# A change to a kernel

A Trainium2 kernel in raw Bass. Each change is traced through the code before it is run; then its result is given, and at the end why.

## The inputs

From the reference program:

~~~python
kernel_name = 'mk_adaln_d2_jaxref_r8_8f4403'
~~~

The reference program's inputs, by name, type and shape:

~~~text
L0_attn_x: float32 [2, 1024, 128]
L0_attn_w_qkv: float32 [384, 128]
L0_attn_w_proj: float32 [128, 128]
L0_attn_b_proj: float32 [128]
L0_attn_lambda_q1: float32 [4]
L0_attn_lambda_k1: float32 [4]
L0_attn_lambda_q2: float32 [4]
L0_attn_lambda_k2: float32 [4]
L0_attn_sub_norm_w: float32 [8]
L0_ffn_Wqkv: float32 [6, 128, 3072]
L0_ffn_q_scale: float32 [6, 64]
L0_ffn_k_scale: float32 [6, 64]
L0_ffn_Wo: float32 [6, 1024, 128]
L0_ffn_ln_g: float32 [6, 128]
L0_ffn_ln_b: float32 [6, 128]
L0_ffn_W1: float32 [6, 128, 682]
L0_ffn_b1: float32 [6, 682]
L0_ffn_W2: float32 [6, 341, 128]
L0_ffn_b2: float32 [6, 128]
L0_c: float32 [2, 128]
L0_wmod: float32 [128, 768]
L1_attn_Wq: float32 [128, 1024]
L1_attn_Wk: float32 [128, 1024]
L1_attn_Wv: float32 [128, 1024]
L1_attn_Wo: float32 [1024, 128]
L1_attn_bo: float32 [128]
L1_ffn_router_indices: int32 [256, 2]
L1_ffn_routing_weights: float32 [256, 8]
L1_ffn_gate_up_proj: float32 [8, 128, 256]
L1_ffn_gate_up_proj_bias: float32 [8, 256]
L1_ffn_down_proj: float32 [8, 128, 128]
L1_ffn_down_proj_bias: float32 [8, 128]
L1_c: float32 [2, 128]
L1_wmod: float32 [128, 768]
~~~

## The kernel

This version passes the check below. Parts that the changes do not touch are left out, as marked.

~~~python
from contextlib import ExitStack
import numpy as np
import concourse.bass as bass
from concourse import mybir
ALU = mybir.AluOpType
ACT = mybir.ActivationFunctionType
AX = mybir.AxisListType
F32 = mybir.dt.float32
BF16 = mybir.dt.bfloat16
I32 = mybir.dt.int32
ds = bass.ds
P = 128
D = 128
BATCHES, N = 2, 1024
TILES_PER_BATCH = N // P
TILES = BATCHES * TILES_PER_BATCH
# ... lines 17 to 19 left out
INNER = HEADS_B * DH
# ... lines 21 to 24 left out
GROUP = 512
GROUPS = BATCHES * N // GROUP
HEADS_A, HD_A = 16, 4
VD_A = 2 * HD_A
# ... lines 29 to 32 left out
SHRINK = 2.0 ** -10
CLIP_A = 2.0 ** 66
OVERFLOW_A = 2.0 ** 128 * SHRINK ** 2 / VD_A
# ... lines 36 to 42 left out
EXPERTS = 8
# ... lines 44 to 48 left out
def rotary_constants():
# ... lines 50 to 56 left out
    scale = base[None, :] ** power[:, None]
    scale = np.concatenate([scale, scale], -1).astype(np.float32)
    cos, sin = np.cos(freqs), np.sin(freqs)
    sin[:, :DH // 2] *= -1
    inv = np.float32(1.0) / scale
# ... lines 62 to 66 left out
    before = np.where(k >= a, 0.0, -1e30)
# ... lines 68 to 72 left out
def group_column(n):
    return (n // 2) * (N + 1) + 1 + (n % 2) * GROUP
def layer_norm(nc, tag, res, src, dst, scale, shift, groups, width, eps, update=None):
    mean_mat, ident = res["mean_mat"], res["ident"]
    chunks = width // P
    with nc.cleanup_on_exit(), ExitStack() as ctx:
        def sb(name, shape, dt=F32):
            return ctx.enter_context(nc.sbuf_tensor(tag + name, shape, dt))
        def sem(name):
            return nc.alloc_semaphore(tag + name)
        centred = [sb(f"centred{i}", [P, width]) for i in range(2)]
        square = [sb(f"square{i}", [P, width]) for i in range(2)]
        sd = [sb(f"sd{i}", [P, chunks]) for i in range(2)]
        inv_sd = [sb(f"inv_sd{i}", [P, chunks]) for i in range(2)]
        normed = [sb(f"normed{i}", [P, width]) for i in range(2)]
# ... lines 88 to 91 left out
        mean_ready = sem("mean_ready")
# ... lines 93 to 98 left out
        normed_ready = sem("normed_ready")
# ... lines 100 to 131 left out
        def _(dve):
# ... lines 133 to 139 left out
            def centre(n):
                at = groups[n][0]
# ... lines 142 to 159 left out
def load_and_modulate(nc, res, x_in, consts_in, c_in, wmod_in):
    x, ident, mod = res["x"], res["ident"], res["mod"]
    with nc.cleanup_on_exit(), ExitStack() as ctx:
        def sb(name, shape, dt=F32):
            return ctx.enter_context(nc.sbuf_tensor("p_" + name, shape, dt))
        def sem(name):
            return nc.alloc_semaphore("p_" + name)
# ... lines 167 to 232 left out
        def _(dve):
            dve.wait_ge(set_up, 8)
            for n in range(GROUPS):
                dve.wait_ge(turned, n + 1)
                at = group_column(n)
                dve.tensor_copy(x[:, at:at + GROUP], ps_x[n % 2][:]).then_inc(held, 1)
            dve.wait_ge(consts_loaded, 64)
            dve.tensor_copy(res["band"][:], band[:]).then_inc(steps, 1)
            dve.tensor_copy(res["ident_b"][:], ident[:]).then_inc(steps, 1)
# ... lines 242 to 244 left out
            dve.tensor_copy(mod[:], raw[:]).then_inc(steps, 1)
            gates = raw[:, :, 2::3, :]
            dve.tensor_scalar(negative[:], gates, -1.0, None, ALU.mult).then_inc(steps, 1)
            dve.tensor_scalar(sign[:], gates, 0.0, 2.0, ALU.is_ge, ALU.mult).then_inc(steps, 1)
            dve.wait_ge(steps, 6)
            dve.tensor_scalar(mod[:, :, 1::3, :], raw[:, :, 1::3, :], 1.0, None, ALU.add).then_inc(steps, 1)
# ... lines 251 to 254 left out
            dve.scalar_tensor_tensor(out=mod[:, :, 2::3, :], in0=sign[:], scalar=-1.0, in1=size[:], op0=ALU.add, op1=ALU.mult).then_inc(steps, 1)
def project_maps(nc, res, h, ins):
    ident = res["ident"]
    terms_q, terms_k, v_aug = res["terms_q"], res["terms_k"], res["v_aug"]
    with nc.cleanup_on_exit(), ExitStack() as ctx:
        def sb(name, shape, dt=F32):
            return ctx.enter_context(nc.sbuf_tensor("q_" + name, shape, dt))
        def sem(name):
            return nc.alloc_semaphore("q_" + name)
# ... lines 264 to 272 left out
        ps_w = ctx.enter_context(nc.psum_tensor("q_ps_w", [P, 4, D], F32))
        ps_qk = [ctx.enter_context(nc.psum_tensor(f"q_ps_qk{i}", [P, GROUP], F32)) for i in range(2)]
        ps_v = [ctx.enter_context(nc.psum_tensor(f"q_ps_v{i}", [P, 4, D], F32)) for i in range(2)]
# ... lines 276 to 290 left out
        block = ctx.enter_context(nc.Block())
        @block.sync
        def _(sp):
            sp.dma_start(w_rows[:, 0:3, :], ins["L0_attn_w_qkv"].rearrange("(a p) n -> p a n", p=P)).then_inc(loaded, 16)
            sp.dma_start(w_rows[:, 3, :], ins["L0_attn_w_proj"]).then_inc(loaded, 16)
            for i, name in enumerate(("q1", "k1", "q2", "k2")):
                sp.dma_start(lam_in[:, i, :], ins["L0_attn_lambda_" + name].rearrange("(o n) -> o n", o=1).to_broadcast([P, HD_A])).then_inc(small_loaded, 16)
            for h_ in range(HEADS_A):
                sp.dma_start(norm_w[VD_A * h_:VD_A * h_ + VD_A, :], ins["L0_attn_sub_norm_w"].rearrange("(p o) -> p o", o=1)).then_inc(small_loaded, 16)
# ... lines 300 to 313 left out
        def _(pe):
            pe.wait_ge(loaded, 32)
            for i in range(4):
                last_mm = pe.transpose(ps_w[:, i, :], w_rows[:, i, :], ident[:])
            last_mm.then_inc(w_turned, 1)
            pe.wait_ge(w_held, 1)
            for i in range(2):
                for n in range(GROUPS):
# ... lines 322 to 324 left out
                    at = group_column(n)
                    pe.matmul(ps_qk[G % 2][:], w_t[:, i, :], h[:, at:at + GROUP], start=True, stop=True).then_inc(qk_ready, 1)
            for n in range(GROUPS):
                if n >= 2:
                    pe.wait_ge(v_held, n - 1)
                for c in range(4):
                    at = group_column(n) + P * c
                    last_mm = pe.matmul(ps_v[n % 2][:, c, :], h[:, at:at + P], w_t[:, 2, :], start=True, stop=True)
                last_mm.then_inc(v_ready, 1)
        @block.scalar
        def _(act):
            for G in range(2 * GROUPS):
# ... lines 337 to 339 left out
                act.activation(split["hi"][i][:, cols], ps_qk[G % 2][:], ACT.Copy).then_inc(hi_ready, 1)
                act.wait_ge(rest_ready, G + 1)
                act.activation(split["mid"][i][:, cols], rest[G % 2][:], ACT.Copy).then_inc(mid_ready, 1)
            act.wait_ge(ones_set, 1)
            for n in range(GROUPS):
                act.wait_ge(v_ready, n + 1)
                act.activation(v_aug[:, 4 * n:4 * n + 4, :, 0:VD_A], ps_v[n % 2][:].rearrange("p c (h e) -> p c h e", e=VD_A), ACT.Copy).then_inc(v_held, 1)
# ... lines 347 to 349 left out
        def _(dve):
# ... lines 351 to 358 left out
                dve.tensor_tensor(rest[G % 2][:], ps_qk[G % 2][:], split["hi"][i][:, cols], ALU.subtract).then_inc(rest_ready, 1)
                dve.wait_ge(mid_ready, G + 1)
                dve.tensor_tensor(split["lo"][i][:, cols], rest[G % 2][:], split["mid"][i][:, cols], ALU.subtract).then_inc(lo_ready, 1)
            dve.wait_ge(small_loaded, 16 * (4 + HEADS_A + 1))
            dve.tensor_tensor(lam_products[:], lam_in[:, 0::2, :], lam_in[:, 1::2, :], ALU.mult).then_inc(lam_steps, 1)
            dve.wait_ge(lam_steps, 1)
            dve.tensor_reduce(lam_sums[:], lam_products[:], AX.X, ALU.add).then_inc(lam_steps, 1)
            dve.wait_ge(exps_ready, 1)
            dve.tensor_tensor(res["minus_lam"][:], lam_exps[:, 1:2], lam_exps[:, 0:1], ALU.subtract).then_inc(lam_steps, 1)
            dve.wait_ge(lam_steps, 3)
            dve.tensor_scalar(res["minus_lam"][:], res["minus_lam"][:], -LAMBDA_INIT, None, ALU.add).then_inc(lam_steps, 1)
            dve.tensor_scalar(res["w_proj"][:], ps_w[:, 3, :], norm_w[:, 0:1], (1.0 - LAMBDA_INIT) * SHRINK, ALU.mult, ALU.mult).then_inc(lam_steps, 1)
# ... lines 371 to 410 stand in the diff
        x_ready = sem("x_ready")
        block = ctx.enter_context(nc.Block())
        @block.sync
        def _(sp):
            for n in range(GROUPS):
                b, lo = n // 2, (n % 2) * GROUP
# ... lines 417 to 423 stand in the diff
        @block.gpsimd
        def _(pool):
            pool.memset(eps[:], EPS_A * SHRINK * SHRINK).then_inc(eps_set, 1)
            for n in range(GROUPS):
# ... lines 428 to 447 stand in the diff
                dve.wait_ge(diff_ready, n + 1)
# ... lines 449 to 465 stand in the diff
            for n in range(GROUPS):
                b = n // 2
                act.wait_ge(clipped_ready, n + 1)
                if n >= 2:
                    act.wait_ge(ms_ready, n - 1)
                act.activation(square[n % 2][:], clipped[n % 2][:], ACT.Square, scale=SHRINK).then_inc(square_ready, 1)
# ... lines 472 to 493 stand in the diff
    with nc.cleanup_on_exit(), ExitStack() as ctx:
        def sb(name, shape, dt=F32):
            return ctx.enter_context(nc.sbuf_tensor("a_" + name, shape, dt))
        def pb(name, shape, dt=F32):
            return ctx.enter_context(nc.psum_tensor("a_" + name, shape, dt))
        def sem(name):
            return nc.alloc_semaphore("a_" + name)
        q_op = [sb(f"q_op{i}", [P, N], BF16) for i in range(RING)]
        k_op = [sb(f"k_op{i}", [P, N], BF16) for i in range(RING)]
        v_op = [sb(f"v_op{i}", [P, TILES_PER_BATCH, 32]) for i in range(2)]
        expT = [sb(f"expT{i}", [P, N]) for i in range(RING)]
        part_max = sb("part_max", [P, TILES_PER_BATCH, 2])
# ... lines 506 to 530 left out
        block = ctx.enter_context(nc.Block())
        @block.sync
        def _(sp):
            sp.wait_ge(cleared, 2 * RING + 2 + RING)
            def operands(M, slot):
                for op, terms in ((q_op, terms_q), (k_op, terms_k)):
                    sp.dma_start(op[slot][0:HD_A * TERMS, :], terms[ds(M, 1)].rearrange("o r n -> (o r) n")).then_inc(operands_in[slot], 16)
# ... lines 538 to 541 left out
            def store(M, par):
                sp.wait_ge(out_held, M + 1)
                for part in range(2):
                    for half in range(2):
                        to = slice(512 * half, 512 * half + 512)
                        for kind in range(2):
                            lo = 32 * (2 * part + half) + VD_A * kind
                            sp.dma_start(sums[kind, par, ds(M // 2, 1), :, part, to].rearrange("o e n -> (o e) n"),
                                         outT[par][lo:lo + VD_A, :]).then_inc(out_sent[par], 16)
# ... lines 551 to 573 left out
        def _(pool):
# ... lines 575 to 583 left out
            def values(i, par, first=False):
                if not first:
                    pool.wait_ge(pv_done, T8 * 2 * (i - 1))
                batch = i // HEADS_A
                pool.tensor_copy(v_op[par][:, :, 0:2 * VD_A],
                                 v_aug[:, ds(batch * T8, T8), ds(i % HEADS_A, 1), :].rearrange("p t o e -> p t (o e)")).then_inc(v_ready, 1)
# ... lines 590 to 596 left out
        def _(act):
            def row_copy(M, par):
                act.wait_ge(row_turned, M + 1)
                act.activation(minus_maxT[par][:], ps_row[:], ACT.Copy).then_inc(row_held, 1)
            def out_copy(M, par):
                act.wait_ge(pv_done, T8 * (M + 1))
                act.activation(outT[par][:], ps_out[:], ACT.Copy).then_inc(out_held, 1)
            row_copy(0, 0)
            def step(turn, u, first=False, last=False):
                M = RING * turn + u
                for kt in range(T8):
# ... lines 608 to 617 left out
                    act.activation(expT[kt % RING][:], ps_scoresT[kt % 2][:], ACT.Exp, scale=SCALE_A).then_inc(exp_ready, 1)
# ... lines 619 to 715 left out
def local_blocks(nc, res, wts):
    y, z, ident, ident_b, mean_mat = res["y"], res["z"], res["ident"], res["ident_b"], res["mean_mat"]
    rope_base, band, inner_tile = res["rope_base"], res["band"], res["inner_tile"]
    PAIRS = HEADS_B // 2
    with nc.cleanup_on_exit(), ExitStack() as ctx:
        def sb(name, shape, dt=F32):
            return ctx.enter_context(nc.sbuf_tensor("b_" + name, shape, dt))
        def pb(name, shape, dt=F32):
            return ctx.enter_context(nc.psum_tensor("b_" + name, shape, dt))
        def sem(name):
            return nc.alloc_semaphore("b_" + name)
# ... lines 727 to 763 left out
        gated = sb("gated", [P, 3, GROUP])
# ... lines 765 to 771 left out
        ps_y = [psD[0][:], psK[:, 0:512]]
# ... lines 773 to 814 left out
        mean_ready = sem("mean_ready")
# ... lines 816 to 826 left out
        gated_ready = sem("gated_ready")
        mlp_ready = sem("mlp_ready")
        y_ready = sem("y_ready")
# ... lines 830 to 834 left out
        def column(t):
            return t * P + t // T8 + 1
        def first_half(l, b):
            return isinstance(l, int) and l == 0 and b == 0
        def stream(eng, step, middle=None, mlp=None):
            def half(l, b, first=False):
                step(l, b, 0, 0, (0,) if first else (0, 1, 2))
                at = l * TILES + b * T8
# ... lines 843 to 866 left out
        def _(sp):
            def load_qkv(l, slot):
                at = slot * 3 * INNER
# ... lines 870 to 916 left out
        def _(pool):
# ... lines 918 to 930 left out
            def step(l, b, s, par, lags, ahead=None):
                T = l * TILES + b * T8 + s
                def add(rot, turned, parts, added):
# ... lines 934 to 1029 left out
        def _(pe):
            pe.wait_ge(zeroed, 4)
            def mean(l, b, n):
# ... lines 1033 to 1176 left out
        def _(dve):
            dve.wait_ge(zeroed, 4)
            def shift_tile(t, par):
                at = column(t)
                dve.tensor_copy(xs[par][0:64, :], y[0:64, ds(at, P)]).then_inc(xs_half, 1)
                dve.tensor_copy(xs[par][64:P, :], y[64:P, ds(at - 1, P)]).then_inc(xs_half, 1)
            def shifted(l, b, n, ended):
                at = group_column(2 * b + n)
# ... lines 1185 to 1194 left out
            def invert(l, b, n):
                G = l * GROUPS + 2 * b + n
                dve.wait_ge(sd_ready, G + 1)
                dve.wait_ge(spread_ready, G)
                dve.reciprocal(inv_sd[:], sd[:]).then_inc(inv_sd_ready, 1)
            def scale(l, b, n):
# ... lines 1201 to 1204 left out
            def step(l, b, s, par, lags, ahead=None):
# ... lines 1206 to 1231 left out
                if 0 in lags:
# ... lines 1233 to 1236 left out
                    dve.reciprocal(inv_norm[:], floored[:]).then_inc(inv_norm_ready, 1)
                if 1 in lags:
# ... lines 1239 to 1242 left out
                    dve.tensor_tensor(rows, scores, row_max[:].unsqueeze(2).to_broadcast([P, HEADS_B, 2 * W]), ALU.subtract).then_inc(shifted_ready, 1)
# ... lines 1244 to 1248 left out
                if 1 in lags:
                    dve.wait_ge(exp_ready, T)
                    dve.tensor_reduce(row_sum[:], rows, AX.X, ALU.add).then_inc(sum_ready, 1)
# ... lines 1252 to 1254 left out
                    dve.reciprocal(inv_sum[:], row_sum[:]).then_inc(inv_sum_ready, 1)
                if 0 in lags:
                    rotary_sin(psK, turned_k, parts_k_ready, 2)
                if 0 in lags:
                    if 1 in lags:
                        dve.wait_ge(v_half, 2 * T)
                    if not isinstance(s, int):
                        dve.wait_ge(y_ready, GROUPS * l + 2 * b)
                    elif 2 in lags:
                        dve.wait_ge(y_ready, GROUPS * l + 2 * b - 2)
                    shift_tile((b * T8 + s + 1) % TILES, 1 - par)
                if ahead:
                    invert(ahead[0], ahead[1], 0)
                if 1 in lags:
# ... lines 1269 to 1271 left out
                    for j in range(P // W):
                        rows = slice(W * j, W * j + W)
                        dve.transpose(probsT[rows, :, :, rows].rearrange("p c h q -> p h c q"), probs[rows]).then_inc(probsT_ready, 1)
                        if j == 0 and ahead:
                            scale(ahead[0], ahead[1], 0)
                elif ahead:
                    scale(ahead[0], ahead[1], 0)
                if 2 in lags:
                    dve.wait_ge(wo_ready, T - 1)
                    at = column(tile_at(b, s, 2))
                    dve.tensor_tensor(z[:, ds(at, P)], y[:, ds(at, P)], psS[:, 0:P], ALU.add).then_inc(z_ready, 1)
            def mlp(l, b, begun, ended):
                for n in range(2):
# ... lines 1285 to 1289 left out
                    for c, (lo, size) in enumerate(CHUNKS):
                        dve.wait_ge(up_ready, 3 * G + c + 1)
                        dve.wait_ge(gelu_ready, 3 * G + c + 1)
                        dve.scalar_tensor_tensor(out=gated[0:size, c, :], in0=ps_up[c][0:size, :], scalar=bias_1[0:size, c:c + 1],
                                                 in1=gelu[0:size, c, :], op0=ALU.add, op1=ALU.mult).then_inc(gated_ready, 1)
                    if n == 0:
                        invert(l, b, 1)
                        scale(l, b, 1)
                    dve.wait_ge(mlp_ready, G + 1)
                    at = group_column(2 * b + n)
                    dve.scalar_tensor_tensor(out=y[:, at:at + GROUP], in0=ps_y[n], scalar=vecs[:, 2:3], in1=z[:, at:at + GROUP],
                                             op0=ALU.add, op1=ALU.add).then_inc(y_ready, 1)
            shift_tile(0, 0)
            stream(dve, step, None, mlp)
def linear_attention(nc, res, h, wts):
    x, ident, causal, mod = res["x"], res["ident"], res["causal"], res["mod"]
    PAIRS = HEADS_C // 2
    AUG = DH + 1
    with nc.cleanup_on_exit(), ExitStack() as ctx:
        def sb(name, shape, dt=F32):
            return ctx.enter_context(nc.sbuf_tensor("c_" + name, shape, dt))
        def pb(name, shape, dt=F32):
            return ctx.enter_context(nc.psum_tensor("c_" + name, shape, dt))
        def sem(name):
            return nc.alloc_semaphore("c_" + name)
# ... lines 1315 to 1319 left out
        gated_bias = sb("gated_bias", [P, BATCHES])
        hs = [sb(f"hs{i}", [P, P]) for i in range(2)]
# ... lines 1322 to 1326 left out
        inv = [sb(f"inv{i}", [P, 4]) for i in range(2)]
        attn = [sb(f"attn{i}", [P, HEADS_C, DH]) for i in range(2)]
        attnT = sb("attnT", [P, PAIRS, P])
        gated = sb("gated", [P, P])
# ... lines 1331 to 1341 left out
        hs_ready = sem("hs_ready")
        proj_ready = sem("proj_ready")
# ... lines 1344 to 1350 left out
        inv_ready = sem("inv_ready")
# ... lines 1352 to 1355 left out
        gated_ready = sem("gated_ready")
# ... lines 1357 to 1359 left out
        def column(turn, par):
            return par * (N + 1) + 1 + turn * P
# ... lines 1362 to 1371 left out
        block = ctx.enter_context(nc.Block())
        @block.sync
        def _(sp):
            for i, (to, name) in enumerate(((w_q, "L1_attn_Wq"), (w_k, "L1_attn_Wk"), (w_v, "L1_attn_Wv"))):
                sp.dma_start(to[:], wts[name]).then_inc(loaded[i], 16)
            sp.dma_start(w_o[:], wts["L1_attn_Wo"].rearrange("(c p) n -> p c n", p=P)).then_inc(loaded[3], 16)
            sp.dma_start(bias_o[:], wts["L1_attn_bo"].rearrange("(p o) -> p o", o=1)).then_inc(bias_in, 16)
        @block.gpsimd
        def _(pool):
            for t in kT + state:
                pool.memset(t[:], 0.0).then_inc(cleared, 1)
            for t in v:
# ... lines 1384 to 1393 stand in the diff
                    eng.tensor_tensor(x[:, ds(at, P)], x[:, ds(at, P)], gated[:], ALU.add).then_inc(x_ready, 1)
            peeled(step)(pool)
        @block.tensor
        def _(pe):
            def step(eng, turn, par, lags, steady):
                g = 2 * turn + par
                prev = 1 - par
                for j in range(4):
                    if 1 in lags:
                        if j == 0:
                            eng.wait_ge(q_held, 2 * g)
                            eng.wait_ge(kT_held, 4 * g)
                        if steady or j >= 2:
                            eng.wait_ge(masked, 4 * (g - 1) + j - 1)
                        for i in range(4):
                            pair, side = 2 * j + i // 2, i % 2
                            last_mm = eng.matmul(ps_products[j % 2][:, i, :], kT[prev][:, pair, side, :], qT[prev][:, pair, :], start=True, stop=True)
                        last_mm.then_inc(products_ready, 1)
                    if 0 in lags:
                        if j == 0:
                            eng.wait_ge(hs_ready, g + 1)
                        if not steady and par == 0:
                            eng.wait_ge(loaded[min(j, 1) if j < 3 else 2], 16)
                        for half in range(2):
                            before, count = ((v_held, 2 * g + half - 1), (q_held, 2 * g + half + 1),
                                             (kT_held, 4 * g + 2 * half + 2), (k_held, 2 * g + half + 1))[j]
                            if j > 0 or steady or par == 1:
                                eng.wait_ge(before, count)
                            if j < 2:
                                for i in range(4):
                                    lo = P * (4 * half + i)
                                    last_mm = eng.matmul(ps_proj[half][:, P * i:P * i + P], (w_q, w_k)[j][:, lo:lo + P], hs[par][:], start=True, stop=True)
                            else:
                                last_mm = eng.matmul(ps_proj[half][:], hs[par][:], (w_k, w_v)[j - 2][:, 512 * half:512 * half + 512], start=True, stop=True)
                            last_mm.then_inc(proj_ready, 1)
                    if 1 in lags:
                        if j == 0:
                            eng.wait_ge(v_held, 2 * g)
                            if steady:
                                eng.wait_ge(state_added, 4 * (g - 1))
                        eng.wait_ge(masked, 4 * (g - 1) + j + 1)
                        if steady or j >= 2:
                            eng.wait_ge(attn_ready, 4 * (g - 1) + j - 1)
                        for pair in (2 * j, 2 * j + 1):
# ... lines 1438 to 1440 left out
                            for side in range(2):
                                last_mm = eng.matmul(ps_out[j % 2][:, lo + AUG * side:lo + AUG * side + AUG], products[j % 2][:, 2 * (pair % 2) + side, :],
                                                     v[prev][:, 2 * pair + side, :], start=False, stop=True, skip_group_check=True)
                        last_mm.then_inc(out_ready, 1)
                    if 2 in lags:
# ... lines 1446 to 1448 left out
                        for i in range(2):
                            last_mm = eng.transpose(ps_turn[:, P * i:P * i + P],
                                                    attn[par][:, 4 * j + 2 * i:4 * j + 2 * i + 2, :].rearrange("p a b -> p (a b)"), ident[:])
                        last_mm.then_inc(turned, 1)
                if 1 in lags:
                    if not steady:
                        eng.wait_ge(loaded[3], 16)
                    eng.wait_ge(k_held, 2 * g)
                    for half in range(2):
                        eng.wait_ge(attn_ready, 4 * (g - 1) + 3 + half)
                        for head in range(8):
                            pair, side = divmod(head, 2)
                            lo = DH * (8 * half + head)
                            last_mm = eng.matmul(ps_out[half][DH * side:DH * side + DH, AUG * pair:AUG * pair + AUG],
                                                 k[prev][:, lo:lo + DH], v[prev][:, 8 * half + head, :], start=True, stop=True)
                        last_mm.then_inc(state_ready, 1)
                if 2 in lags:
                    eng.wait_ge(attnT_held, 4 * (g - 1))
                    eng.wait_ge(gated_ready, g - 2)
# ... lines 1468 to 1473 left out
        def _(act):
            act.wait_ge(ones_set, 2)
            def step(eng, turn, par, lags, steady):
                g = 2 * turn + par
                for j in range(4):
                    if 0 in lags and j == 3:
                        if steady:
                            eng.wait_ge(state_ready, 2 * (g - 1))
                        for half in range(2):
                            eng.wait_ge(proj_ready, 8 * g + 7 + half)
                            eng.activation(v[par][:, 8 * half:8 * half + 8, 0:DH], ps_proj[half][:].rearrange("p (h e) -> p h e", e=DH), ACT.Copy).then_inc(v_held, 1)
                    if 2 in lags:
                        eng.wait_ge(turned, 4 * (g - 2) + j + 1)
                        eng.wait_ge(wo_ready, g - 2)
                        eng.activation(attnT[:, 2 * j:2 * j + 2, :].rearrange("p a b -> p (a b)"), ps_turn[:], ACT.Copy).then_inc(attnT_held, 1)
                if 2 in lags:
                    eng.wait_ge(wo_ready, g - 1)
                    eng.wait_ge(x_ready, g - 2)
                    eng.activation(gated[:], ps_wo[:], ACT.Identity, scale=mod[:, 1, 2, par:par + 1], bias=gated_bias[:, par:par + 1]).then_inc(gated_ready, 1)
# ... lines 1493 to 1495 left out
        def _(dve):
            dve.wait_ge(bias_in, 16)
            dve.tensor_scalar(gated_bias[:], mod[:, 1, 2, :], bias_o[:, 0:1], None, ALU.mult).then_inc(bias_ready, 1)
            dve.wait_ge(cleared, 4)
            def normalise(eng, T, j, par):
                eng.wait_ge(out_ready, 4 * T + j + 1)
                sums = ps_out[j % 2][:, 0:4 * AUG].rearrange("p (h e) -> p h e", e=AUG)
                eng.reciprocal(inv[j % 2][:], sums[:, :, DH]).then_inc(inv_ready, 1)
                eng.wait_ge(inv_ready, 4 * T + j + 1)
                eng.tensor_tensor(attn[par][:, 4 * j:4 * j + 4, :], sums[:, :, 0:DH],
                                  inv[j % 2][:].unsqueeze(2).to_broadcast([P, 4, DH]), ALU.mult).then_inc(attn_ready, 1)
            def step(eng, turn, par, lags, steady):
# ... lines 1508 to 1513 stand in the diff
                        if steady or j >= 2:
                            eng.wait_ge(out_ready, 4 * T + j - 1)
                        eng.tensor_tensor(products[j % 2][:], ps_products[j % 2][:], causal[:].unsqueeze(1).to_broadcast([P, 4, P]), ALU.mult).then_inc(masked, 1)
                        if j == 0 and steady:
                            eng.wait_ge(turned, 4 * (T - 1))
                        if j > 0:
                            normalise(eng, T, j - 1, prev)
                    if 0 in lags and j < 3:
                        if steady and j == 0:
                            eng.wait_ge(out_ready, 4 * (g - 1))
                        if steady and j == 1:
                            eng.wait_ge(products_ready, 4 * (g - 1))
                        if steady and j == 2:
                            eng.wait_ge(state_ready, 2 * (g - 1))
                        for half in range(2):
                            eng.wait_ge(proj_ready, 8 * g + 2 * j + half + 1)
                            cols = slice(4 * half, 4 * half + 4)
                            if j == 0:
                                eng.tensor_scalar(qT[par][:, cols, :].rearrange("p a b -> p (a b)"), ps_proj[half][:], 0.0, FLOOR_C, ALU.max, ALU.add).then_inc(q_held, 1)
                            elif j == 1:
                                for side in range(2):
                                    rows = slice(DH * side, DH * side + DH)
                                    eng.tensor_scalar(kT[par][rows, cols, side, :], ps_proj[half][rows, :].rearrange("p (a b) -> p a b", b=P),
                                                      0.0, FLOOR_C, ALU.max, ALU.add).then_inc(kT_held, 1)
                            else:
                                eng.tensor_scalar(k[par][:, 512 * half:512 * half + 512], ps_proj[half][:], 0.0, FLOOR_C, ALU.max, ALU.add).then_inc(k_held, 1)
                if 1 in lags:
                    normalise(eng, T, 3, prev)
                    for half in range(2):
                        eng.wait_ge(state_ready, 2 * T + half + 1)
                        for side in range(2):
                            rows = slice(DH * side, DH * side + DH)
                            to = state[prev][rows, 4 * half:4 * half + 4, side, :]
                            eng.tensor_tensor(to, to, ps_out[half][rows, 0:4 * AUG].rearrange("p (a e) -> p a e", e=AUG), ALU.add).then_inc(state_added, 1)
            peeled(step)(dve)
def experts(nc, res, h, wts):
    x, ident = res["x"], res["ident"]
    PARTS = ROUTED // P
    tokens = slice(1, 1 + ROUTED)
    with nc.cleanup_on_exit(), ExitStack() as ctx:
        def sb(name, shape, dt=F32):
            return ctx.enter_context(nc.sbuf_tensor("d_" + name, shape, dt))
        def pb(name, shape, dt=F32):
            return ctx.enter_context(nc.psum_tensor("d_" + name, shape, dt))
        def sem(name):
            return nc.alloc_semaphore("d_" + name)
# ... lines 1560 to 1563 left out
        bias = sb("bias", [P, 2, EXPERTS])
# ... lines 1565 to 1601 left out
        block = ctx.enter_context(nc.Block())
# ... lines 1603 to 1611 left out
        def _(pool):
            for e in range(EXPERTS):
                pool.memset(numbers[:, e:e + 1], float(e)).then_inc(numbers_set, 1)
            for e in range(EXPERTS):
# ... lines 1616 to 1620 left out
                pool.tensor_tensor(inter[s][:], up1[s][:], weighted[s][:], ALU.mult).then_inc(inter_ready, 1)
        @block.tensor
        def _(pe):
            pe.wait_ge(loaded, 64)
            for i in range(2):
                last_mm = pe.transpose(ps_small[:, EXPERTS * i:EXPERTS * i + EXPERTS], bias_rows[:, i::2], ident[0:EXPERTS, 0:EXPERTS])
            last_mm.then_inc(small_turned, 1)
            def expert_in(e):
# ... lines 1629 to 1637 left out
                for c in range(PARTS):
                    last_mm = pe.matmul(ps_weight[s][:, P * c:P * c + P], weight[:, c, e:e + 1].to_broadcast([P, P]), ident[:], start=True, stop=True)
# ... lines 1640 to 1699 left out
            dve.scalar_tensor_tensor(out=x[:, tokens], in0=ps_out[:], scalar=res["mod"][:, 1, 5, 0:1], in1=x[:, tokens],
                                     op0=ALU.mult, op1=ALU.add).then_inc(x_ready, 1)
def store(nc, res, out):
    x, ident = res["x"], res["ident"]
    with nc.cleanup_on_exit(), ExitStack() as ctx:
        rows = [ctx.enter_context(nc.sbuf_tensor(f"o_rows{n}", [P, 4, D], F32)) for n in range(GROUPS)]
        ps_rows = [ctx.enter_context(nc.psum_tensor(f"o_ps_rows{n}", [P, 4, D], F32)) for n in range(GROUPS)]
        turned = nc.alloc_semaphore("o_turned")
# ... lines 1708 to 1711 left out
        def _(pe):
            for n in range(GROUPS):
                for c in range(4):
                    at = group_column(n) + P * c
# ... lines 1716 to 1729 left out
def build(nc, ins, consts, out):
    terms_q = nc.dram_tensor("terms_q", [MAPS, HD_A * TERMS, N], BF16).ap()
    terms_k = nc.dram_tensor("terms_k", [MAPS, HD_A * TERMS, N], BF16).ap()
    sums = nc.dram_tensor("sums", [2, 2, BATCHES * HEADS_A, VD_A, 2, N], F32).ap()
    with ExitStack() as ctx:
        def sb(name, shape, dt=F32):
            return ctx.enter_context(nc.sbuf_tensor(name, shape, dt))
        res = {
            "x": sb("x", [P, STATE]), "y": sb("y", [P, STATE]), "z": sb("z", [P, STATE]),
            "mod": sb("mod", [P, 2, 6, BATCHES]),
            "ident": sb("ident", [P, P]), "ident_b": sb("ident_b", [P, P], BF16),
            "mean_mat": sb("mean_mat", [P, P]), "head_mean": sb("head_mean", [P, P]),
            "causal": sb("causal", [P, P]), "eps": sb("eps", [P, 1]),
# ... lines 1743 to 1745 left out
        mod, y = res["mod"], res["y"]
        load_and_modulate(nc, res, ins["L0_attn_x"], consts, [ins["L0_c"], ins["L1_c"]], [ins["L0_wmod"], ins["L1_wmod"]])
        layer_norm(nc, "n0a_", res, res["x"], y, mod[:, 0, 1, :], mod[:, 0, 0, :], STATE_GROUPS, GROUP, res["eps"][:, 0:1])
        with ExitStack() as inner:
            def sb_a(name, shape, dt=F32):
                return inner.enter_context(nc.sbuf_tensor(name, shape, dt))
# ... lines 1752 to 1759 left out
        layer_norm(nc, "n1a_", res, res["x"], res["z"], mod[:, 1, 1, :], mod[:, 1, 0, :], STATE_GROUPS, GROUP, res["eps"][:, 0:1],
                   update=(y, mod[:, 0, 5, :]))
# ... lines 1762 to 1798 left out
~~~

## The check

Each version is built for the chip and then run in the instruction-level simulator with its race detector on. The run must end, and the outputs must be finite and agree with the reference within bounds. A version can fail by a data race, a semaphore race, a deadlock, NaN or inf, wrong values, a read of memory that it has not written, or a refusal by the build. The simulator fills memory that was never written with NaN and refuses most reads of bytes that still belong to an earlier tile.

## Change 1, to the kernel above

~~~diff
--- before.py
+++ after.py
@@ -371,40 +371,48 @@
             gate = res["mod"][:, 0, 2, :]
             dve.tensor_scalar(res["gated_bias"][:], gate, res["proj_bias"][:, 0:1], None, ALU.mult).then_inc(lam_steps, 1)
 def join_maps(nc, res):
-    x, sums, head_mean = res["x"], res["sums"], res["head_mean"]
+    x, sums, head_mean, ident = res["x"], res["sums"], res["head_mean"], res["ident"]
     with nc.cleanup_on_exit(), ExitStack() as ctx:
         def sb(name, shape, dt=F32):
             return ctx.enter_context(nc.sbuf_tensor("j_" + name, shape, dt))
         def sem(name):
             return nc.alloc_semaphore("j_" + name)
+        CH = GROUP // P
         got = [sb(f"got{i}", [P, 2, 2, 2, GROUP]) for i in range(2)]
-        total = [sb(f"total{i}", [P, 2, 2, GROUP]) for i in range(2)]
-        inv = [sb(f"inv{i}", [P, 2, GROUP]) for i in range(2)]
+        numerators = [sb(f"numerators{i}", [P, 2, GROUP]) for i in range(2)]
+        denominators = [sb(f"denominators{i}", [P, 2, GROUP]) for i in range(2)]
+        inv = [sb(f"inv{i}", [P, 2, CH, HEADS_A]) for i in range(2)]
         mean = [sb(f"mean{i}", [P, 2, GROUP]) for i in range(2)]
         diff = [sb(f"diff{i}", [P, GROUP]) for i in range(2)]
         clipped = [sb(f"clipped{i}", [P, GROUP]) for i in range(2)]
         square = [sb(f"square{i}", [P, GROUP]) for i in range(2)]
         eps = sb("eps", [P, 1])
-        kept = [sb(f"kept{i}", [P, GROUP]) for i in range(2)]
-        rms = [sb(f"rms{i}", [P, GROUP]) for i in range(2)]
-        inv_rms = [sb(f"inv_rms{i}", [P, GROUP]) for i in range(2)]
+        rms = [sb(f"rms{i}", [P, CH, HEADS_A]) for i in range(2)]
+        inv_rms = [sb(f"inv_rms{i}", [P, CH, HEADS_A]) for i in range(2)]
+        kept = [sb(f"kept{i}", [P, CH, HEADS_A]) for i in range(2)]
         normed = [sb(f"normed{i}", [P, GROUP]) for i in range(2)]
         gated = [sb(f"gated{i}", [P, GROUP]) for i in range(2)]
-        ps_ms = [ctx.enter_context(nc.psum_tensor(f"j_ps_ms{i}", [P, GROUP], F32)) for i in range(2)]
-        ps_y = [ctx.enter_context(nc.psum_tensor(f"j_ps_y{i}", [P, GROUP], F32)) for i in range(2)]
+        ps_den = ctx.enter_context(nc.psum_tensor("j_ps_den", [P, 2, CH, HEADS_A], F32))
+        ps_inv = ctx.enter_context(nc.psum_tensor("j_ps_inv", [P, 2, GROUP], F32))
+        ps_ms = ctx.enter_context(nc.psum_tensor("j_ps_ms", [P, CH, HEADS_A], F32))
+        ps_kept = ctx.enter_context(nc.psum_tensor("j_ps_kept", [P, GROUP], F32))
+        ps_y = ctx.enter_context(nc.psum_tensor("j_ps_y", [P, GROUP], F32))
         sums_in = [sem(f"sums_in{i}") for i in range(2)]
         numerators_ready = sem("numerators_ready")
         denominators_ready = sem("denominators_ready")
+        den_turned = sem("den_turned")
         inv_ready = sem("inv_ready")
+        inv_spread = sem("inv_spread")
         mean_ready = sem("mean_ready")
         diff_ready = sem("diff_ready")
         clipped_ready = sem("clipped_ready")
         eps_set = sem("eps_set")
-        kept_ready = sem("kept_ready")
         square_ready = sem("square_ready")
         ms_ready = sem("ms_ready")
         rms_ready = sem("rms_ready")
         inv_rms_ready = sem("inv_rms_ready")
+        kept_ready = sem("kept_ready")
+        kept_spread = sem("kept_spread")
         normed_ready = sem("normed_ready")
         y_ready = sem("y_ready")
         gated_ready = sem("gated_ready")
@@ -417,7 +425,7 @@
                 if n >= 2:
                     sp.wait_ge(numerators_ready, n - 1)
                     sp.wait_ge(denominators_ready, n - 1)
-                for kind in range(2):
+                for kind in (1, 0):
                     for side in range(2):
                         sp.dma_start(got[n % 2][:, kind, side], sums[kind, side, b * HEADS_A:b * HEADS_A + HEADS_A, :, :, lo:lo + GROUP]
                                      .rearrange("h e s n -> (h e) s n")).then_inc(sums_in[n % 2], 16)
@@ -428,20 +436,23 @@
                 pool.wait_ge(sums_in[n % 2], 64 * (n // 2 + 1))
                 if n >= 2:
                     pool.wait_ge(mean_ready, n - 1)
-                pool.tensor_tensor(total[n % 2][:, 0], got[n % 2][:, 0, :, 0, :], got[n % 2][:, 0, :, 1, :], ALU.add).then_inc(numerators_ready, 1)
+                pool.tensor_tensor(numerators[n % 2][:], got[n % 2][:, 0, :, 0, :], got[n % 2][:, 0, :, 1, :], ALU.add).then_inc(numerators_ready, 1)
         @block.vector
         def _(dve):
-            for n in range(GROUPS):
-                at = group_column(n)
+            def add_denominators(n):
                 dve.wait_ge(sums_in[n % 2], 64 * (n // 2 + 1))
                 if n >= 2:
-                    dve.wait_ge(inv_ready, n - 1)
-                dve.tensor_tensor(total[n % 2][:, 1], got[n % 2][:, 1, :, 0, :], got[n % 2][:, 1, :, 1, :], ALU.add).then_inc(denominators_ready, 1)
-                dve.wait_ge(denominators_ready, n + 1)
-                dve.reciprocal(inv[n % 2][:], total[n % 2][:, 1]).then_inc(inv_ready, 1)
-                dve.wait_ge(inv_ready, n + 1)
+                    dve.wait_ge(den_turned, n - 1)
+                dve.tensor_tensor(denominators[n % 2][:], got[n % 2][:, 1, :, 0, :], got[n % 2][:, 1, :, 1, :], ALU.add).then_inc(denominators_ready, 1)
+            def invert(n):
+                dve.wait_ge(den_turned, n + 1)
+                if n >= 2:
+                    dve.wait_ge(inv_spread, n - 1)
+                dve.reciprocal(inv[n % 2][:], ps_den[:]).then_inc(inv_ready, 1)
+            def join(n):
+                dve.wait_ge(inv_spread, n + 1)
                 dve.wait_ge(numerators_ready, n + 1)
-                dve.tensor_tensor(mean[n % 2][:], total[n % 2][:, 0], inv[n % 2][:], ALU.mult).then_inc(mean_ready, 1)
+                dve.tensor_tensor(mean[n % 2][:], numerators[n % 2][:], ps_inv[:], ALU.mult).then_inc(mean_ready, 1)
                 dve.wait_ge(mean_ready, n + 1)
                 dve.scalar_tensor_tensor(out=diff[n % 2][:], in0=mean[n % 2][:, 1], scalar=res["minus_lam"][:, 0:1], in1=mean[n % 2][:, 0],
                                          op0=ALU.mult, op1=ALU.add).then_inc(diff_ready, 1)
@@ -449,17 +460,34 @@
                 if n >= 2:
                     dve.wait_ge(square_ready, n - 1)
                 dve.tensor_scalar(clipped[n % 2][:], diff[n % 2][:], CLIP_A, -CLIP_A, ALU.min, ALU.max).then_inc(clipped_ready, 1)
+            def keep(n):
                 dve.wait_ge(rms_ready, n + 1)
                 dve.reciprocal(inv_rms[n % 2][:], rms[n % 2][:]).then_inc(inv_rms_ready, 1)
                 dve.wait_ge(inv_rms_ready, n + 1)
                 if n >= 2:
-                    dve.wait_ge(y_ready, n - 1)
-                dve.scalar_tensor_tensor(out=kept[n % 2][:], in0=ps_ms[n % 2][:], scalar=OVERFLOW_A, in1=inv_rms[n % 2][:],
+                    dve.wait_ge(kept_spread, n - 1)
+                dve.scalar_tensor_tensor(out=kept[n % 2][:], in0=ps_ms[:], scalar=OVERFLOW_A, in1=inv_rms[n % 2][:],
                                          op0=ALU.is_lt, op1=ALU.mult).then_inc(kept_ready, 1)
-                dve.wait_ge(kept_ready, n + 1)
-                dve.tensor_tensor(normed[n % 2][:], diff[n % 2][:], kept[n % 2][:], ALU.mult).then_inc(normed_ready, 1)
+            def update(n):
+                at = group_column(n)
                 dve.wait_ge(gated_ready, n + 1)
                 dve.tensor_tensor(x[:, at:at + GROUP], x[:, at:at + GROUP], gated[n % 2][:], ALU.add).then_inc(x_ready, 1)
+            add_denominators(0)
+            invert(0)
+            for n in range(GROUPS):
+                if n + 1 < GROUPS:
+                    add_denominators(n + 1)
+                join(n)
+                if n + 1 < GROUPS:
+                    invert(n + 1)
+                keep(n)
+                dve.wait_ge(kept_spread, n + 1)
+                if n >= 2:
+                    dve.wait_ge(y_ready, n - 1)
+                dve.tensor_tensor(normed[n % 2][:], diff[n % 2][:], ps_kept[:], ALU.mult).then_inc(normed_ready, 1)
+                if n >= 1:
+                    update(n - 1)
+            update(GROUPS - 1)
         @block.scalar
         def _(act):
             act.wait_ge(eps_set, 1)
@@ -472,22 +500,51 @@
                 act.wait_ge(ms_ready, n + 1)
                 if n >= 2:
                     act.wait_ge(inv_rms_ready, n - 1)
-                act.activation(rms[n % 2][:], ps_ms[n % 2][:], ACT.Sqrt, bias=eps[:, 0:1]).then_inc(rms_ready, 1)
+                act.activation(rms[n % 2][:], ps_ms[:], ACT.Sqrt, bias=eps[:, 0:1]).then_inc(rms_ready, 1)
                 act.wait_ge(y_ready, n + 1)
                 if n >= 2:
                     act.wait_ge(x_ready, n - 1)
-                act.activation(gated[n % 2][:], ps_y[n % 2][:], ACT.Identity, scale=res["mod"][:, 0, 2, b:b + 1], bias=res["gated_bias"][:, b:b + 1]).then_inc(gated_ready, 1)
+                act.activation(gated[n % 2][:], ps_y[:], ACT.Identity, scale=res["mod"][:, 0, 2, b:b + 1], bias=res["gated_bias"][:, b:b + 1]).then_inc(gated_ready, 1)
         @block.tensor
         def _(pe):
+            head_column = head_mean[:, ::VD_A]
+            def denominators_of(n):
+                pe.wait_ge(denominators_ready, n + 1)
+                if n >= 1:
+                    pe.wait_ge(inv_ready, n)
+                for side in range(2):
+                    for c in range(CH):
+                        last_mm = pe.matmul(ps_den[:, side, c, :], denominators[n % 2][:, side, P * c:P * c + P], head_column, start=True, stop=True)
+                last_mm.then_inc(den_turned, 1)
+                pe.wait_ge(inv_ready, n + 1)
+                if n >= 1:
+                    pe.wait_ge(mean_ready, n)
+                for side in range(2):
+                    for c in range(CH):
+                        last_mm = pe.matmul(ps_inv[:, side, P * c:P * c + P], inv[n % 2][:, side, c, :].unsqueeze(2).to_broadcast([P, HEADS_A, VD_A]),
+                                            ident[:], start=True, stop=True)
+                last_mm.then_inc(inv_spread, 1)
+            denominators_of(0)
             for n in range(GROUPS):
+                if n + 1 < GROUPS:
+                    denominators_of(n + 1)
                 pe.wait_ge(square_ready, n + 1)
-                if n >= 2:
-                    pe.wait_ge(kept_ready, n - 1)
-                pe.matmul(ps_ms[n % 2][:], head_mean[:], square[n % 2][:], start=True, stop=True).then_inc(ms_ready, 1)
+                if n >= 1:
+                    pe.wait_ge(kept_ready, n)
+                for c in range(CH):
+                    last_mm = pe.matmul(ps_ms[:, c, :], square[n % 2][:, P * c:P * c + P], head_column, start=True, stop=True)
+                last_mm.then_inc(ms_ready, 1)
+                pe.wait_ge(kept_ready, n + 1)
+                if n >= 1:
+                    pe.wait_ge(normed_ready, n)
+                for c in range(CH):
+                    last_mm = pe.matmul(ps_kept[:, P * c:P * c + P], kept[n % 2][:, c, :].unsqueeze(2).to_broadcast([P, HEADS_A, VD_A]),
+                                        ident[:], start=True, stop=True)
+                last_mm.then_inc(kept_spread, 1)
                 pe.wait_ge(normed_ready, n + 1)
-                if n >= 2:
-                    pe.wait_ge(gated_ready, n - 1)
-                pe.matmul(ps_y[n % 2][:], res["w_proj"][:], normed[n % 2][:], start=True, stop=True).then_inc(y_ready, 1)
+                if n >= 1:
+                    pe.wait_ge(gated_ready, n)
+                pe.matmul(ps_y[:], res["w_proj"][:], normed[n % 2][:], start=True, stop=True).then_inc(y_ready, 1)
 def attention_maps(nc, res):
     terms_q, terms_k, v_aug, sums = res["terms_q"], res["terms_k"], res["v_aug"], res["sums"]
     ident_b = res["ident_b"]
@@ -1384,10 +1441,6 @@
                 pool.memset(t[:], 1.0).then_inc(ones_set, 1)
             def step(eng, turn, par, lags, steady):
                 g = 2 * turn + par
-                if 0 in lags:
-                    if steady:
-                        eng.wait_ge(proj_ready, 8 * (g - 1))
-                    eng.tensor_copy(hs[par][:], h[:, ds(column(turn, par), P)]).then_inc(hs_ready, 1)
                 if 2 in lags:
                     eng.wait_ge(gated_ready, g - 1)
                     at = column(turn - 1, par)
@@ -1508,6 +1561,10 @@
                 g = 2 * turn + par
                 prev = 1 - par
                 T = g - 1
+                if 0 in lags:
+                    if steady:
+                        eng.wait_ge(proj_ready, 8 * (g - 1))
+                    eng.tensor_copy(hs[par][:], h[:, ds(column(turn, par), P)]).then_inc(hs_ready, 1)
                 for j in range(4):
                     if 1 in lags:
                         eng.wait_ge(products_ready, 4 * T + j + 1)
~~~

### Trace

**Step 1: the hunks.**
- Header of `join_maps`: brings in `ident`. `total` splits into `numerators` and `denominators`, and `inv`, `rms`, `inv_rms`, `kept` shrink to head columns. PSUM becomes `ps_den`, `ps_inv`, `ps_ms`, `ps_kept`, `ps_y`, each single. New semaphores are `den_turned`, `inv_spread`, `kept_spread`.
- Sync: the kinds load in order (1, 0).
- Pool: writes `numerators`.
- Vector: split into `add_denominators`, `invert`, `join`, `keep`, `update`, software pipelined.
- Scalar: reads the single `ps_ms` and `ps_y`.
- Tensor: new head-compressing and spreading matmuls.
- `linear_attention`: the `hs` copy moves from pool to vector, with its wait.

**Step 2: space and banks.** The old `total` took 2 x 8 KiB. `numerators` and `denominators` take 2 x 4 KiB each, the same sum, and the other buffers shrink. PSUM per partition is 512 B, 4096 B, 256 B, 2048 B and 2048 B. With whole banks per tensor that is 1+2+1+1+1 = 6 of 8. If tensors were packed unpadded, `ps_kept` would start at 4864 and its third chunk would cross byte 6144. The printed lines do not show how raw allocation pads. `ps_small` in `experts` is another PSUM tensor in the passing file, but its allocation is left out, so a small risk remains. Within `ps_inv`, each output is 512 B at a multiple of 512 B, so no matmul crosses a bank if the tensor starts on one.

**Step 3: algebra of the compression.** `pe.matmul(ps_den[:, side, c, :], denominators[...][:, side, P * c:P * c + P], head_column, ...)` has a stationary [128 rows, 128 tokens] and a moving [128 rows, 16]. The output is [token, head], the sum over rows of den times `head_mean[row, 8h]`. The old `ps_ms` used `head_mean` to form head means, and `OVERFLOW_A` divides by `VD_A`, so column 8h averages the eight rows of head h. The construction line is left out. Are the eight denominator rows equal? `store` sends `VD_A` rows per kind, and the old code divided row by row by them; they come from the ones columns of `v_aug`. The mean equals each row.

**Step 4: algebra of the spread.** The stationary is `inv[...][:, side, c, :].unsqueeze(2).to_broadcast([P, HEADS_A, VD_A])`, 16 x 8 = 128 columns, and the moving operand is `ident`. Output[m, t] = inv[t, m // 8], matching rows `(h e)` and the column order of `ps_inv[:, side, P*c+t]`. The same holds for `kept`. A zero-step stationary already exists in `weight[:, c, e:e + 1].to_broadcast([P, P])`, though with one free dim. Two free dims for a stationary is new; the Trainium skill describes operands as start address plus step/count pairs up to 4-D, and this pattern fits. Both operands are F32 in SBUF and the output is F32 PSUM.

**Step 5: could identity spreading make NaN from inf times zero?** `clipped` is bounded by 2^66, and scaled by 2^-10 and squared it gives 2^112, finite. `rms` has a positive bias under the root, so `inv_rms` is finite and `kept` is finite or 0. `inv` would be infinite only for a zero denominator, which already broke the old product. No new source appears.

**Step 6: accumulation bits.** Every new matmul has `start=True, stop=True`. Several share a bank, so each clears the bank's bits. The Trainium skill (PSUM) says bits are cleared and not data, and nothing accumulates here, so earlier columns survive.

**Step 7: trip n=0 by hand.** DVE adds denominators(0), giving `denominators_ready` 1. PE makes `den_turned` 1. DVE inverts, `inv_ready` 1. PE spreads, `inv_spread` 1. DVE `add_denominators(1)` makes 2, then `join(0)` takes `inv_spread` 1 and `numerators_ready` 1 and makes `mean_ready`, `diff_ready`, `clipped_ready` 1. PE in `denominators_of(1)` has 2 and `inv_ready` 1, giving `den_turned` 2, then needs `inv_ready` 2 and `mean_ready` 1. DVE `invert(1)` comes after `join(0)` and supplies it. PE goes on to `ps_ms` with `square_ready` 1; ACT roots; `keep(0)` makes `kept_ready` 1; PE makes `kept_spread` 1; DVE makes `normed_ready` 1; PE makes `y_ready` 1; ACT makes `gated_ready` 1. No cycle.

**Step 8: trips n=1 and n=2.** At n=1, `add_denominators(2)` needs `den_turned` 1. `join(1)` needs `inv_spread` 2, reached. `invert(2)` needs `den_turned` 3; PE has issued y(0) and needs only `denominators_ready` 3 and `inv_ready` 2. After `normed(1)`, `update(0)` needs `gated_ready` 1, which needs only `y_ready` 1. At n=2, ACT's gated waits `x_ready` 1, already given by `update(0)`. `normed(2)` waits `y_ready` 1.

**Step 9: last trip n=3.** No further adding or inverting is done. `join(3)` takes `inv_spread` 4 from `denominators_of(3)`, called at n=2 and fed by `invert(3)` at n=2. ACT's gated(3) needs `x_ready` 2, from `update(1)` at n=2. `update(2)` and `update(3)` finish with `gated_ready` 3 and 4. It drains.

**Step 10: single PSUM buffers.** Is each reader finished before PE rewrites?
- `ps_den`: `pe.wait_ge(inv_ready, n)`.
- `ps_inv`: `pe.wait_ge(mean_ready, n)`.
- `ps_kept`: `pe.wait_ge(normed_ready, n)`.
- `ps_y`: `pe.wait_ge(gated_ready, n)`.
- `ps_ms` has two readers. PE waits `kept_ready` n. DVE's `keep` first waits `rms_ready`, so ACT's read is complete and the two never meet in the bank.

**Step 11: SBUF rings.** `denominators` is guarded by `den_turned` n-1, `inv` by `inv_spread` n-1, `kept` by `kept_spread` n-1, `normed` by `y_ready` n-1, `numerators` by `mean_ready` n-1. `diff[n % 2]` is overwritten in `join(n)` after normed(n-2) read it; `update(n-2)` at trip n-1 waited `gated_ready` n-1, which follows that read. `inv_rms` is covered because `kept_spread` n-1 was waited at trip n-2. `rms` keeps `inv_rms_ready` n-1. `got` keeps both sync waits; the loading order is irrelevant, since both readers wait for the full 64.

**Step 12: the moved `hs` copy.** Does DVE wait for PE's last use of `hs[par]`? PE adds 8 to `proj_ready` per g, so 8(g-1) covers g-2, the same slot. DVE passed `proj_ready` 8(g-1) values at step g-2 only partly (j<3), but the explicit wait covers j=3. PE finishes those without needing the new `hs`, so it does not hang. PE's step g needs `hs_ready` g+1, given at the start of DVE's step g. DVE's step g-1 ends on `state_ready` 2(g-2)+2, produced in PE's step g-1.

**Step 13: ordering lost with the pool copy.** PE formerly learned through `hs_ready` that the pool memsets were done. `dve.wait_ge(cleared, 4)` covers `kT` and `state`, and `act.wait_ge(ones_set, 2)` covers `v` before `v_held`. `h`, `hs` and `column` are visible in DVE's closure, and DVE already uses `ds` slices elsewhere.

**Step 14: weighing.** No race or cycle was found. The riskiest new access is the single `ps_ms` shared by ACT, DVE and PE, closed by `dve.wait_ge(rms_ready, n + 1)` and `pe.wait_ge(kept_ready, n)`. What remains open is the builder's acceptance of a broadcast stationary with two free dims and PSUM padding. The forecast is a pass.

Verdict before the run: it passes the check (chance of passing: 83 in 100).

### Result

The version was refused by the build.

~~~text
AssertionError: matmul: the stationary operand (lhsT) lowers to [[128, 128], [1, 16], [0, 8]], which must be a [K, M] pattern with exactly one free dimension (got 3 dims including the partition dim); slice or rearrange lhsT so its free dims merge (the compiler back end: "RHS AP can only have one free dimension")
  line 1814, in build: join_maps(nc, res_a)
  line 508, in join_maps: @block.tensor
  line 527, in _: denominators_of(0)
  line 524, in denominators_of: last_mm = pe.matmul(ps_inv[:, side, P * c:P * c + P], inv[n % 2][:, side, c, :].unsqueeze(2).to_broadcast([P, HEADS_A, VD_A]),
~~~

## Trying a fix

The message refuses the stationary operand of the `ps_inv` matmul, reached from `denominators_of(0)`. Its pattern is a partition entry [128, 128], then sixteen heads at step 1 and eight repeats at step 0. These last two cannot merge: one head step would have to equal 8 x 0, but it is 1. Change 1 set this off by handing `unsqueeze(2).to_broadcast([P, HEADS_A, VD_A])` directly to the stationary side. Step 4 saw the two free dims but judged them legal. The `ps_kept` matmul has the same slip. A repair must supply 128 adjacent columns per chunk. The Vector instructions that already write `inv` and `kept` can repeat each head value eight times through their input patterns, so no instruction or semaphore is added and the head-column matmuls stay.

~~~diff
--- before.py
+++ after.py
@@ -382,5 +382,5 @@
         numerators = [sb(f"numerators{i}", [P, 2, GROUP]) for i in range(2)]
         denominators = [sb(f"denominators{i}", [P, 2, GROUP]) for i in range(2)]
-        inv = [sb(f"inv{i}", [P, 2, CH, HEADS_A]) for i in range(2)]
+        inv = [sb(f"inv{i}", [P, 2 * CH * HEADS_A, VD_A]) for i in range(2)]
         mean = [sb(f"mean{i}", [P, 2, GROUP]) for i in range(2)]
         diff = [sb(f"diff{i}", [P, GROUP]) for i in range(2)]
@@ -390,5 +390,5 @@
         rms = [sb(f"rms{i}", [P, CH, HEADS_A]) for i in range(2)]
         inv_rms = [sb(f"inv_rms{i}", [P, CH, HEADS_A]) for i in range(2)]
-        kept = [sb(f"kept{i}", [P, CH, HEADS_A]) for i in range(2)]
+        kept = [sb(f"kept{i}", [P, CH * HEADS_A, VD_A]) for i in range(2)]
         normed = [sb(f"normed{i}", [P, GROUP]) for i in range(2)]
         gated = [sb(f"gated{i}", [P, GROUP]) for i in range(2)]
@@ -449,5 +449,5 @@
                 if n >= 2:
                     dve.wait_ge(inv_spread, n - 1)
-                dve.reciprocal(inv[n % 2][:], ps_den[:]).then_inc(inv_ready, 1)
+                dve.reciprocal(inv[n % 2][:], ps_den[:].rearrange("p s c h -> p (s c h)").unsqueeze(2).to_broadcast([P, 2 * CH * HEADS_A, VD_A])).then_inc(inv_ready, 1)
             def join(n):
                 dve.wait_ge(inv_spread, n + 1)
@@ -467,5 +467,6 @@
                 if n >= 2:
                     dve.wait_ge(kept_spread, n - 1)
-                dve.scalar_tensor_tensor(out=kept[n % 2][:], in0=ps_ms[:], scalar=OVERFLOW_A, in1=inv_rms[n % 2][:],
+                dve.scalar_tensor_tensor(out=kept[n % 2][:], in0=ps_ms[:].rearrange("p c h -> p (c h)").unsqueeze(2).to_broadcast([P, CH * HEADS_A, VD_A]), scalar=OVERFLOW_A,
+                                         in1=inv_rms[n % 2][:].rearrange("p c h -> p (c h)").unsqueeze(2).to_broadcast([P, CH * HEADS_A, VD_A]),
                                          op0=ALU.is_lt, op1=ALU.mult).then_inc(kept_ready, 1)
             def update(n):
@@ -522,5 +523,6 @@
                 for side in range(2):
                     for c in range(CH):
-                        last_mm = pe.matmul(ps_inv[:, side, P * c:P * c + P], inv[n % 2][:, side, c, :].unsqueeze(2).to_broadcast([P, HEADS_A, VD_A]),
+                        at = HEADS_A * (CH * side + c)
+                        last_mm = pe.matmul(ps_inv[:, side, P * c:P * c + P], inv[n % 2][:, at:at + HEADS_A, :].rearrange("p a b -> p (a b)"),
                                             ident[:], start=True, stop=True)
                 last_mm.then_inc(inv_spread, 1)
@@ -539,5 +541,5 @@
                     pe.wait_ge(normed_ready, n)
                 for c in range(CH):
-                    last_mm = pe.matmul(ps_kept[:, P * c:P * c + P], kept[n % 2][:, c, :].unsqueeze(2).to_broadcast([P, HEADS_A, VD_A]),
+                    last_mm = pe.matmul(ps_kept[:, P * c:P * c + P], kept[n % 2][:, HEADS_A * c:HEADS_A * c + HEADS_A, :].rearrange("p a b -> p (a b)"),
                                         ident[:], start=True, stop=True)
                 last_mm.then_inc(kept_spread, 1)
~~~

Each spreading matmul now reads 16 x 8 = 128 adjacent columns, which merge into one free dim, with the same values in the same order. The semaphores still guard the same slots. `inv` and `kept` return to their sizes before the change, 4 KiB and 2 KiB per slot, so the space fits. The remaining risks are acceptance of repeated PSUM inputs on Vector, PSUM padding, and later faults that the refusal hid. A pass is expected. Chance of passing: 85 in 100.

The patched version passed the check.

The pass confirms that dense `inv` and `kept` slices meet the build's rule and that the simulator finds no fault behind the refusal; the patched version was not run on a chip. The patch cures the fault for the check. It gives up part of the change: `inv` and `kept` are full width again, so the reciprocal of the denominators again writes 1024 elements per partition instead of 128. `rms` and `inv_rms` stay narrow. The two halves were not tested apart. The try said that a repair must supply 128 adjacent columns per chunk. That is stricter than the rule in the message, which asks for one free dim and not for adjacent columns: the passing kernel hands `bias_rows[:, i::2]`, whose column step is 2, to `pe.transpose`, where it is the stationary operand. Dense columns are one way to meet the rule.

## Why change 1 failed

Outside the DoubleRow modes, the build requires a matmul's stationary operand to have exactly one free dimension after merging; this rule comes from the message, which cites the compiler back end. Two free dims that both count more than one element merge only where the outer step equals the inner step times the inner count. Before the change the stationary operands of `join_maps` were `head_mean[:]` and `res["w_proj"][:]`, plain tiles whose columns form one run.

On a chip. The build refuses this version, so no program exists and nothing reaches a chip.

The trace in hindsight. Step 4 went wrong. It noticed that "Two free dims for a stationary is new" and closed it with "this pattern fits", taking the general start-plus-step/count encoding of up to four dims as permission for lhsT. The precedent it named, `weight[:, c, e:e + 1].to_broadcast([P, P])`, has one free dim, step 0 and count 128, and so lends no support. Visible stationary slices of the passing kernel, such as `kT[prev][:, pair, side, :]`, have one free dim as well, and the `attn` slice given to `pe.transpose` is merged by `rearrange("p a b -> p (a b)")` first.

Step 14 did list the builder's acceptance as open, yet ranked it below a pass and named `ps_ms` as the riskiest access. The PSUM doubt of step 2 did not bite: the patched version keeps those tensors, and it passed.

To carry over. When a change feeds a broadcast view to a matmul as lhsT, write out its step/count pairs and check that the free dims merge into one. A repeat (step 0, count above 1) nested inside a dim with a nonzero step and a count above 1 does not merge. Writing the repeated values out in memory first, as the patch does, is one way to get a single free dim.
